# A change to a kernel

A Trainium2 kernel in raw Bass. Each change is traced through the code before it is run; then its result is given, and at the end why.

## The inputs

From the reference program:

~~~python
kernel_name = 'mk_gnn_resnorm_d4_gnn_r32_0fcd2e'
~~~

The reference program's inputs, by name, type and shape:

~~~text
x: float32 [3125, 128]
src: int32 [53125]
dst: int32 [53125]
edge_attr_64: float32 [53125, 64]
edge_weight: float32 [53125]
edge_weight1: float32 [53125, 1]
L0_gnn_W_lin: float32 [128, 128]
L0_gnn_b_lin: float32 [128]
L0_gnn_W_msg: float32 [128, 128]
L0_gnn_b_msg: float32 [128]
L0_gnn_W_upd: float32 [256, 128]
L0_gnn_b_upd: float32 [128]
L1_gnn_msg_W: float32 [2, 128, 257]
L1_gnn_msg_b: float32 [2, 128]
L1_gnn_gru_Wih: float32 [2, 384, 128]
L1_gnn_gru_Whh: float32 [2, 384, 128]
L1_gnn_gru_bih: float32 [2, 384]
L1_gnn_gru_bhh: float32 [2, 384]
L2_gnn_fw1: float32 [64, 128]
L2_gnn_fb1: float32 [128]
L2_gnn_fw2: float32 [128, 128]
L2_gnn_fb2: float32 [128]
L2_gnn_aw1: float32 [128, 128]
L2_gnn_ab1: float32 [128]
L2_gnn_aw2: float32 [128, 128]
L2_gnn_ab2: float32 [128]
L3_gnn_W1_l: float32 [128, 256]
L3_gnn_b1: float32 [256]
L3_gnn_W1_r: float32 [128, 256]
L3_gnn_W2_l: float32 [256, 128]
L3_gnn_b2: float32 [128]
L3_gnn_W2_r: float32 [256, 128]
~~~

## The kernel

This version passes the check below. Parts that the changes do not touch are left out, as marked.

~~~python
from contextlib import ExitStack
import concourse.bass as bass
from concourse import mybir
F32 = mybir.dt.float32
I32 = mybir.dt.int32
BF16 = mybir.dt.bfloat16
# ... lines 7 to 12 stand in the diff
D = 128
R = 64
NT = -(-N_NODES // P)
NP = NT * P
HALF = NP // 2
TE = 416
NB = NT + 1
G = 8
NS = -(-(TE + NB) // G) * G
REC = 132
NG = TE // G
# ... lines 24 to 33 stand in the diff
        def sb(name, shape, dt=F32):
            return ctx.enter_context(nc.sbuf_tensor(name, shape, dt))
        def sem(name):
            return ctx.enter_context(nc.semaphore(name))
        def dram(name, shape, dt=F32):
# ... lines 39 to 46 stand in the diff
        SIDE = sb("SIDE", [P, NB, D])
        BIG = sb("BIG", [P, U * NP])
        block = [BIG[:, u * NP:(u + 1) * NP] for u in range(U)]
        whole_side = SIDE[:, :, :].rearrange("p j f -> p (j f)")
        whole_res = RES[:, :, :].rearrange("p j f -> p (j f)")
        whole_x2 = X2[:, :, :].rearrange("p j f -> p (j f)")
        iota_i = whole_side[:, 0:NP].bitcast(I32)
        def area(base, at, n, copies, dt=F32):
            v = base[:, at:at + n * copies]
            v = v.bitcast(dt) if dt != F32 else v
            return v.rearrange("p (c n) -> p c n", c=copies)
# ... lines 58 to 80 left out
        gate_bias = sb("gate_bias", [1, 2, 4 * D])
# ... lines 82 to 88 stand in the diff
        W1_l, W1_r = sb("W1_l", [P, 2 * D]), sb("W1_r", [P, 2 * D])
# ... lines 90 to 92 left out
        ident = sb("ident", [P, P])
# ... lines 94 to 104 stand in the diff
        hi_f = sb("hi_f", [P, TE])
        cut = sb("cut", [P, TE])
        meta = sb("meta", [P, TE, 4])
# ... lines 108 to 110 left out
        tiles_i = sb("tiles_i", [P, NB], I32)
        tiles_s = sb("tiles_s", [P, NB], I32)
        tiles_f = sb("tiles_f", [P, NB])
# ... lines 114 to 120 stand in the diff
        bucket_i = sb("bucket_i", [P, NS], I32)
        H = G // 2
        attr = area(BIG, 0, G * P, 2)[0:R]
        pre = area(whole_res, 0, H * P, 2)
        mag = area(whole_res, 2 * H * P, H * P, 2)
        ex = area(whole_res, 4 * H * P, H * P, 2)
        lg = area(whole_x2, 0, H * P, 2)
# ... lines 128 to 141 stand in the diff
        x_s = sb("x_s", [P, D])
# ... lines 143 to 153 left out
        rstd = sb("rstd", [P, NT])
# ... lines 155 to 161 stand in the diff
                made[name] = sem(name)
            return made[name]
        def ge(eng, name, value):
            if not isinstance(value, int) or value > 0:
                eng.wait_ge(s(name), value)
        def rounds(eng, n, step):
# ... lines 168 to 173 stand in the diff
                n[0] = n[0] + 1
                ins.then_inc(s(name), 1)
                eng.wait_ge(s(name), n[0])
            return link
# ... lines 178 to 183 stand in the diff
            sp.dma_start(src_i, a["src"]).then_inc(s("src_in"), 16)
            sp.dma_start(dst_i, a["dst"]).then_inc(s("dst_in"), 16)
            sp.dma_start(dist, a["edge_weight"]).then_inc(s("dist_in"), 16)
            sp.dma_start(cut[:, :], a["edge_weight1"]).then_inc(s("weight_in"), 16)
            sp.dma_start(X[:, :, 0:D], a["x"].rearrange("(j p) f -> p j f", p=P)).then_inc(s("x_in"), 16)
            sp.wait_ge(s("zeros_set"), 1)
            for k in range(G):
                sp.dma_start(records.rearrange("(k p m) f -> k p (m f)", k=G, p=P)[k], zero_rows)\
                  .then_inc(s("records_cleared"), 16)
# ... lines 193 to 198 left out
            sp.wait_ge(s("pos_ready"), 1)
            rounds(sp, NG // 2, load_attr)
            for v in range(2):
# ... lines 202 to 225 stand in the diff
                stream(q)
            sp.wait_ge(s("L1b_x"), NT)
            sp.dma_start(x_rows.rearrange("(j p) f -> p j f", p=P), X[:, :, 0:D]).then_inc(s("x_rows_out"), 16)
# ... lines 229 to 240 left out
            sp.wait_ge(s("L3b_x"), NT)
            last = NT - 1
            sp.dma_start(out[0:last * P, :].rearrange("(j p) f -> p j f", p=P), X[:, 0:last, 0:D])\
              .then_inc(s("out_done"), 16)
            sp.dma_start(out[last * P:N_NODES, :], X[0:N_NODES - last * P, last, 0:D])\
              .then_inc(s("out_done"), 16)
            sp.wait_ge(s("out_done"), 32)
# ... lines 248 to 253 stand in the diff
            pool.affine_select(out=ident[:, :], in_=ident[:, :], compare_op=ALU.not_equal, fill=1.0, base=0,
                               pattern=[[-1, P]], channel_multiplier=1).then_inc(s("ident_set"), 1)
            pool.affine_select(out=before[:, :], in_=before[:, :], compare_op=ALU.is_ge, fill=0.0, base=-1,
                               pattern=[[1, P]], channel_multiplier=-1).then_inc(s("before_set"), 1)
            pool.wait_ge(s("records_cleared"), 16 * G)
# ... lines 259 to 294 left out
        def _(act):
            weights = [
# ... lines 297 to 302 left out
                (aw1[:, :], a["aw1"]), (ab1[:, :], a["ab1"]), (aw2[:, :], a["aw2"]), (ab2[:, :], a["ab2"]),
# ... lines 304 to 309 stand in the diff
            act.wait_ge(s("dist_clamped"), 1)
            act.activation(dist, picked, ACT.Sin, scale=-PI / CUTOFF, bias=half_pi[:, :]).then_inc(s("cosine"), 1)
            act.wait_ge(s("weights_in"), 16 * len(weights))
            nc.scalar.preload_act_table_set(EXP_AND_LN)
            def filter_functions(o):
                for m in range(4):
# ... lines 316 to 321 left out
                    act.wait_ge(s("ex_ready"), c + 1)
# ... lines 323 to 354 stand in the diff
                act.activation(row_s[0:1, :], bank[3][0:1, 2 * D:3 * D], ACT.Copy).then_inc(s("L0_turned_out"), 1)
                act.wait_ge(s("L0_h"), i + 1)
                act.activation(h_s[:, 0:D], bank[4][:, 0:D], ACT.Identity, bias=b_lin[:, :]).then_inc(s("L0_h_out"), 1)
                act.activation(h_s[:, D:2 * D], bank[4][:, D:2 * D], ACT.Copy).then_inc(s("L0_h_out"), 1)
            each_tile(l0)
            norm("L0")
            def l1(layer):
                def step(i):
                    act.wait_ge(s(f"{layer}_turned"), i + 1)
                    act.activation(t_s[:, :], bank[3][:, 0:3 * D], ACT.Copy).then_inc(s(f"{layer}_turned_out"), 1)
                    act.activation(row_s[:, :], bank[3][0:2, 3 * D:4 * D], ACT.Copy)\
                       .then_inc(s(f"{layer}_turned_out"), 1)
                    act.wait_ge(s(f"{layer}_agg"), i + 1)
                    act.activation(h_s[:, 0:D], bank[4][:, 0:D], ACT.Copy).then_inc(s(f"{layer}_agg_out"), 1)
                    act.wait_ge(s(f"{layer}_gates_in"), i + 1)
                    ge(act, layer + ("_res" if layer == "L1b" else "_x"), i)
                    act.activation(gates[:, :], bank[5][:, 0:2 * D], ACT.Sigmoid).then_inc(s(f"{layer}_gates"), 1)
                    act.wait_ge(s(f"{layer}_new_in"), i + 1)
                    act.activation(g_t[:, 2, :], g_t[:, 1, :], ACT.Tanh).then_inc(s(f"{layer}_new"), 1)
                return step
            each_tile(l1("L1a"))
            each_tile(l1("L1b"))
# ... lines 377 to 400 left out
        def _(dve):
            link = steps(dve, "dve_setup")
            dve.memset(zero_rows, 0.0).then_inc(s("zeros_set"), 1)
            for to, value in ((ones[:, :], 1.0), (ones_t[:, :], 1.0), (eps_t[:, :], EPS), (half_pi[:, :], PI / 2),
                              (half[:, :], 0.5), (X[:, :, D:D + 1], 1.0), (meta[:, :, 3:4], 0.0), (pos[:, :], 0.0)):
                dve.memset(to, value).then_inc(s("consts_set"), 1)
            dve.wait_ge(s("consts_set"), 8)
# ... lines 408 to 415 stand in the diff
                link(dve.tensor_scalar(hot, hi_f[:, :], iota_bucket[:, bass.ds(b, 1)], None, ALU.is_equal))
                link(dve.tensor_tensor_scan(scan, ones_t[:, :], hot, 0.0, ALU.mult, ALU.add))
# ... lines 418 to 436 left out
            link(dve.tensor_copy(tiles_f[:, :], tiles_s[:, :]))
# ... lines 438 to 447 stand in the diff
                    pos[:, :], onehot_all[:, bass.ds(b, 1), :].rearrange("p o t -> p (o t)"),
                    shift[:, bass.ds(b, 1)], pos[:, :], ALU.mult, ALU.add))
            dve.tensor_copy(pos_i[:, :], pos[:, :]).then_inc(s("pos_ready"), 1)
# ... lines 451 to 456 stand in the diff
                dve.tensor_tensor(rec[:, v, w * H:(w + 1) * H, 0:D],
                                  bank[2 + w].rearrange("p (k f) -> p k f", k=H),
                                  cut[:, bass.ds(c * H, H)].unsqueeze(2).to_broadcast([P, H, D]),
                                  ALU.mult).then_inc(s("rec_filter"), 1)
            def filter_vectors(o):
                for m in range(4):
                    c, w, v = 4 * o + m, m % 2, m // 2
                    dve.wait_ge(s("pre_ready"), c + 1)
# ... lines 465 to 474 stand in the diff
                    dve.scalar_tensor_tensor(soft[:, w, :], pre[:, w, :], 0.0, lg[:, w, :], ALU.max, ALU.add)\
# ... lines 476 to 535 stand in the diff
                        i = U * o + u
                        dve.tensor_scalar(tile_of(X, i), tile_of(RES, i), mean[:, bass.ds(i, 1)],
# ... lines 538 to 567 left out
            each_tile("L0", l0)
            def l1(layer, x, final):
                def step(i, sums):
                    link = steps(dve, f"{layer}_steps", (6 if final else 5) * i)
                    link(dve.tensor_copy(x_s[:, :], tile_of(x, i)))
                    link(dve.tensor_scalar(dx[:, :], tile_of(x, i), deg_w[:, bass.ds(i, 1), 1], None, ALU.mult))
                    link(dve.tensor_copy(dcol[:, 0:2], deg_w[:, bass.ds(i, 1), :].rearrange("p o c -> p (o c)")))
                    dve.tensor_copy(y_s[:, :], sums[:, 0:D]).then_inc(s(f"{layer}_taken"), 1)
                    dve.wait_ge(s(f"{layer}_gates"), i + 1)
                    dve.tensor_tensor(g_t[:, 0, :], gates[:, 0:D], bank[5][:, 3 * D:4 * D], ALU.mult)\
                       .then_inc(s(f"{layer}_gated"), 1)
                    dve.wait_ge(s(f"{layer}_gated"), i + 1)
                    dve.tensor_tensor(g_t[:, 1, :], g_t[:, 0, :], bank[5][:, 2 * D:3 * D], ALU.add)\
                       .then_inc(s(f"{layer}_new_in"), 1)
                    dve.wait_ge(s(f"{layer}_new"), i + 1)
                    link(dve.tensor_tensor(g_t[:, 3, :], tile_of(x, i), g_t[:, 2, :], ALU.subtract))
                    link(dve.tensor_tensor(g_t[:, 4, :], gates[:, D:2 * D], g_t[:, 3, :], ALU.mult))
                    if final:
                        link(dve.tensor_tensor(g_t[:, 3, :], g_t[:, 2, :], g_t[:, 4, :], ALU.add))
                        dve.tensor_tensor(tile_of(RES, i), tile_of(X, i), g_t[:, 3, :], ALU.add)\
                           .then_inc(s(f"{layer}_res"), 1)
                    else:
                        dve.tensor_tensor(tile_of(X2, i), g_t[:, 2, :], g_t[:, 4, :], ALU.add)\
                           .then_inc(s(f"{layer}_x"), 1)
# ... lines 592 to 594 left out
            each_tile("L1b", l1("L1b", X2, True))
# ... lines 596 to 650 left out
            def l3b(i, sums):
# ... lines 652 to 654 left out
                dve.tensor_tensor(tile_of(RES, i), y_s[:, :], tile_of(X, i), ALU.add).then_inc(s("L3b_res"), 1)
            each_tile("L3b", l3b)
        @blk.tensor
        def _(pe):
            pe.wait_ge(s("consts_set"), 8)
            pe.wait_ge(s("before_set"), 1)
            pe.wait_ge(s("ident_set"), 1)
            pe.wait_ge(s("counts_ready"), 1)
# ... lines 663 to 675 stand in the diff
                last.then_inc(s("filter_done"), 1)
            def filters(o):
                for m in range(4):
# ... lines 679 to 681 left out
# ... lines 682 to 719 stand in the diff
                def five(o):
                    for u in range(U):
                        i = U * o + u
                        pe.wait_ge(s(f"block_in{u}"), 16 * (q * NO + o + 1))
                        ge(pe, f"{layer}_taken", i - 1)
                        for k in range(len(stages) + 1):
                            for j in range(cuts[k], cuts[k + 1]):
                                last = pe.matmul(bank[u % 3][:, 0:width], block[u][:, j * P:(j + 1) * P],
                                                 x[:, j, 0:width], start=(j == 0), stop=(j == NT - 1),
                                                 skip_group_check=True)
# ... lines 730 to 757 left out
            def l1(layer, t, x):
                def turn(i):
                    pe.wait_ge(s(f"{layer}_taken"), i + 1)
                    pe.transpose(bank[3][:, 0:D], y_s[:, :], ident[:, :])
                    pe.transpose(bank[3][:, D:2 * D], dx[:, :], ident[:, :])
                    pe.transpose(bank[3][:, 2 * D:3 * D], x_s[:, :], ident[:, :])
                    pe.transpose(bank[3][0:2, 3 * D:4 * D], dcol[:, 0:2], ident[:, :]).then_inc(s(f"{layer}_turned"), 1)
# ... lines 765 to 770 left out
                def gate(i):
# ... lines 772 to 774 left out
                    pe.matmul(b5[:, 0:3 * D], h_s[:, 0:D], W_ih[:, t, :], start=True, stop=False,
                              skip_group_check=True)
                    pe.matmul(b5[:, 0:2 * D], xt, W_hh[:, t, 0:2 * D], start=False, stop=False, skip_group_check=True)
                    pe.matmul(b5[:, 3 * D:4 * D], xt, W_hh[:, t, 2 * D:3 * D], start=False, stop=False,
                              skip_group_check=True)
# ... lines 780 to 798 left out
            def l2(o):
# ... lines 800 to 810 left out
                for u in range(U):
                    to = flat[:, 4 * 512 + u * D:4 * 512 + (u + 1) * D]
                    pe.matmul(to, asp[:, u * D:(u + 1) * D], aw2[:, :], start=True, stop=False)
                    last = pe.matmul(to, ones[0:1, :], ab2[:, :], start=False, stop=True)
# ... lines 815 to 820 left out
            def l3_hidden(i):
                pe.wait_ge(s("L3a_turned_out"), i + 1)
                for c in range(2):
                    pe.matmul(bank[4][:, c * D:(c + 1) * D], W1_l[:, c * D:(c + 1) * D], t_s[:, 0:D],
                              start=True, stop=False)
                    last = pe.matmul(bank[4][:, c * D:(c + 1) * D], W1_r[:, c * D:(c + 1) * D], t_s[:, D:2 * D],
# ... lines 827 to 839 left out
def kernel(x, src, dst, edge_attr_64, edge_weight, edge_weight1, L0_gnn_W_lin, L0_gnn_b_lin, L0_gnn_W_msg,
# ... lines 841 to 856 left out
    laid = {
# ... lines 858 to 863 left out
        "wc_b": np.stack([msg_w[:, :, 2 * D], np.asarray(L1_gnn_msg_b)]),
# ... lines 865 to 871 stand in the diff
        "b2": np.concatenate([np.zeros_like(ab2), np.asarray(L3_gnn_b2).reshape(1, D)], axis=1),
# ... lines 873 to 883 left out
~~~

## The check

Each version is built for the chip and then run in the instruction-level simulator with its race detector on. The run must end, and the outputs must be finite and agree with the reference within bounds. A version can fail by a data race, a semaphore race, a deadlock, NaN or inf, wrong values, a read of memory that it has not written, or a refusal by the build. The simulator fills memory that was never written with NaN and refuses most reads of bytes that still belong to an earlier tile.

## Change 1, to the kernel above

~~~diff
--- before.py
+++ after.py
@@ -7,6 +7,7 @@
 F16 = mybir.dt.float16
 ALU = mybir.AluOpType
 ACT = mybir.ActivationFunctionType
+AX = mybir.AxisListType
 P = 128
 N_NODES = 3125
 N_EDGES = 53125
@@ -24,10 +25,19 @@
 SG = NS // G
 U = 5
 NO = NT // U
+CT = 4
+CW = CT * P
+NC = -(-NT // CT)
+KT = 4
+TT = NS // KT
+NPAIR = NC * NS
+RING = 4
+N_WEIGHTS = 26
 EPS = 1e-5
 PI = 3.141592653589793
 CUTOFF = 5.0
 EXP_AND_LN = "natural_log_exp_and_others"
+assert TT <= P and NS <= CW and CW <= 512 and HALF <= 2048
 assert P * TE >= N_EDGES and NO * U == NT and NG % 2 == 0 and SG % 2 == 0
 def build(nc, a, out):
     with ExitStack() as ctx:
@@ -39,8 +49,8 @@
             return nc.dram_tensor(name, shape, dt, kind="Internal").ap()
         records = dram("records", (NS * P, REC))
         x_rows = dram("x_rows", (NP, D))
-        by_source = dram("by_source", (NT, P, NP))
-        by_dest = dram("by_dest", (NT, P, NP))
+        by_source = dram("by_source", (NT, P, NC * CW))
+        by_dest = dram("by_dest", (NC * CT, P, NP))
         X = sb("X", [P, NT, REC])
         X2 = sb("X2", [P, NT, REC])
         RES = sb("RES", [P, NT, D])
@@ -82,7 +92,9 @@
         fw1 = sb("fw1", [R, D])
         fb1 = sb("fb1", [P, 1])
         fw2 = sb("fw2", [P, D])
-        fb2 = sb("fb2", [1, G // 2 * D])
+        fb2 = sb("fb2", [3, G // 2 * D])
+        fb2_parts = sb("fb2_parts", [3, G // 2 * D], BF16)
+        ones16 = sb("ones16", [3, P], BF16)
         aw1, aw2 = sb("aw1", [P, D]), sb("aw2", [P, D])
         ab1 = sb("ab1", [P, 1])
         ab2 = sb("ab2", [1, D])
@@ -94,11 +106,12 @@
         before = sb("before", [P, P])
         ones = sb("ones", [P, P])
         ones_t = sb("ones_t", [P, TE])
-        iota_node = sb("iota_node", [P, NP], F16)
+        iota_local = sb("iota_local", [P, CW], F16)
+        tile_at_i = sb("tile_at_i", [P, KT], I32)
+        tile_at = sb("tile_at", [P, KT])
         iota_one = sb("iota_one", [P, P])
         iota_one16 = sb("iota_one16", [P, P], BF16)
         iota_bucket = sb("iota_bucket", [P, 32])
-        iota_slot = BIG[:, 4 * NP + 2 * NS:4 * NP + 3 * NS]
         eps_t = sb("eps_t", [P, 1])
         half_pi = sb("half_pi", [P, 1])
         half = sb("half", [P, 1])
@@ -114,7 +127,6 @@
         tiles_n = sb("tiles_n", [P, NB])
         ends = sb("ends", [P, NB])
         starts = sb("starts", [P, NB])
-        starts_i = sb("starts_i", [P, NB], I32)
         shift0 = sb("shift0", [P, NB])
         shift = sb("shift", [P, NB])
         bucket_of = sb("bucket_of", [P, NS])
@@ -128,14 +140,46 @@
         soft = area(whole_x2, 2 * H * P, H * P, 2)
         rec = sb("rec", [P, 2, G, REC])
         idx = sb("idx", [P, 2, G], I32)
+        w_part = sb("w_part", [P, TE, 4], BF16)
+        w_rest = area(BIG, 2 * G * P, TE, 2)
+        row_in = area(BIG, 4 * G * P, H * P // 2, 2, BF16).rearrange("p c (k n) -> p c k n", k=H)
+        bucket_in = area(BIG, 5 * G * P, H * NB // 2, 2, BF16).rearrange("p c (k b) -> p c k b", k=H)
+        w_in = area(BIG, 6 * G * P, H * 3 * NB // 2, 2, BF16).rearrange("p c (k w b) -> p c k w b", k=H, w=3)
+        fb2_rest = area(BIG, 7 * G * P, H * D, 2)[0:3]
+        fb2_three = area(BIG, 8 * G * P, H * D // 2, 4, BF16)[0:3]
         smeta = sb("smeta", [P, NS, 4])
         col_f = sb("col_f", [P, NS])
         col_i = sb("col_i", [P, NS], I32)
-        w_part = sb("w_part", [P, NS, 4], BF16)
-        w_rest = area(BIG, 4 * NP, NS, 2)
-        row_hot = sb("row_hot", [P, 2, P], BF16)
-        node_hot = area(BIG, 2 * NP, NP // 2, 2, BF16)
-        wsum3 = sb("wsum3", [P, NT, 4])
+        wsum3 = sb("wsum3", [P, NT])
+        row_c, col_c = BIG[:, 6144:6144 + NS], BIG[:, 6144 + NS:6144 + 2 * NS]
+        iota_slot = BIG[:, 6144 + 2 * NS:6144 + 3 * NS]
+        at = 6144 + 3 * NS
+        row_t = area(BIG, at, KT * P // 2, 1, F16)[0:TT, 0, :]
+        col_t = area(BIG, at + KT * P // 2, KT * P // 2, 1, F16)[0:TT, 0, :]
+        col_next, col_valid, beyond = [BIG[0:TT, at + k * KT * P:at + (k + 1) * KT * P] for k in (1, 2, 3)]
+        pair_hot = area(BIG, at + 4 * KT * P, KT * NS // 2, 2, F16)[0:TT].rearrange("p c (k n) -> p c k n", k=KT)
+        many = sb("many", [TT, NC + 1, KT])
+        member = sb("member", [TT, KT, NC + 1])
+        start_hot = sb("start_hot", [TT, KT, NB])
+        first = sb("first", [TT, KT])
+        counted = sb("counted", [TT, KT])
+        below_end = sb("below_end", [TT, KT, NT])
+        members = sb("members", [TT, NC])
+        chunk_ends = sb("chunk_ends", [TT, NC])
+        chunk_starts = sb("chunk_starts", [TT, NC])
+        chunk_starts_i = sb("chunk_starts_i", [TT, NC], I32)
+        rank_a = sb("rank_a", [TT, KT, NC])
+        pair_rank = sb("pair_rank", [TT, KT, NC])
+        bounds_f = sb("bounds_f", [1, NC, NT])
+        bounds = sb("bounds", [1, 1 + NC * NT], I32)
+        pair_row = whole_side[:, 0:NPAIR]
+        pair_col = whole_x2[:, 0:NPAIR]
+        assert NPAIR <= NB * D and NPAIR <= NT * REC and at + 4 * KT * P + KT * NS <= U * NP
+        stripe = area(BIG, 0, CW, U)
+        turned = area(BIG, U * CW, CW, U)
+        node_hot = area(BIG, 2 * U * CW, CW // 2, RING, BF16)
+        row_hot = sb("row_hot", [P, RING, P], BF16)
+        assert 2 * U * CW + RING * CW // 2 <= 6144
         deg_w = sb("deg_w", [P, NT, 2])
         rdeg = sb("rdeg", [P, NT])
         y_s = sb("y_s", [P, D])
@@ -155,7 +199,6 @@
         PS = ctx.enter_context(nc.psum_tensor("PS", [P, 8, 512], F32))
         bank = [PS[:, k, :] for k in range(8)]
         flat = PS[:, :, :].rearrange("p k n -> p (k n)")
-        W_AT = NP
         made = {}
         def s(name):
             if name not in made:
@@ -168,6 +211,13 @@
             step(0)
             with eng.Fori(1, n) as o:
                 step(o)
+        def chunked(eng, step):
+            step(0, 0)
+            with eng.Fori(1, NO) as o:
+                step(0, o)
+            with eng.Fori(1, NC) as c:
+                with eng.Fori(0, NO) as o:
+                    step(c, o)
         def steps(eng, name, base=0):
             n = [base]
             def link(ins):
@@ -178,6 +228,7 @@
         def load(words, engine, low, high):
             return nc.values_load_multi_w_load_instructions(words, (engine,), min_val=low, max_val=high)[1]
         blk = ctx.enter_context(nc.Block())
+        NORMED = ("L0", "L1b", "L2", "L3b")
         DENSE = ("L0", "L1a", "L1b", "L3a", "L3b")
         @blk.sync
         def _(sp):
@@ -202,24 +253,27 @@
                 sp.wait_ge(s(f"scattered{v}"), 16 * TE // 2)
             sp.dma_start(smeta[:, :, :], records.rearrange("(t p) f -> p t f", p=P)[:, :, D:REC])\
               .then_inc(s("smeta_in"), 16)
-            with sp.Fori(0, NO) as o:
+            def store(c, o):
                 for u in range(U):
                     i = U * o + u
-                    sp.wait_ge(s("stripe_out"), 2 * i + 2)
-                    sp.dma_start(by_dest[:, :, bass.ds(i * P, P)].rearrange("j p n -> p j n"),
-                                 block[0].rearrange("p (j n) -> p j n", n=P)).then_inc(s("stripe_stored"), 16)
-                    sp.wait_ge(s("turned_out"), 2 * i + 2)
-                    sp.dma_start(by_source[bass.ds(i, 1)].rearrange("o p n -> p (o n)"),
-                                 block[1]).then_inc(s("turned_stored"), 16)
-            sp.wait_ge(s("stripe_stored"), 16 * NT)
-            sp.wait_ge(s("turned_stored"), 16 * NT)
+                    k = NT * c + i
+                    sp.wait_ge(s("stripe_out"), k + 1)
+                    sp.dma_start(by_dest[bass.ds(c * CT, CT), :, bass.ds(i * P, P)].rearrange("j p n -> p j n"),
+                                 stripe[:, u, :].rearrange("p (j n) -> p j n", n=P)).then_inc(s(f"stripe_stored{u}"), 16)
+                    sp.wait_ge(s("turned_out"), k + 1)
+                    sp.dma_start(by_source[bass.ds(i, 1), :, bass.ds(c * CW, CW)].rearrange("o p n -> p (o n)"),
+                                 turned[:, u, :]).then_inc(s(f"turned_stored{u}"), 16)
+            chunked(sp, store)
+            for u in range(U):
+                sp.wait_ge(s(f"stripe_stored{u}"), 16 * NC * NO)
+                sp.wait_ge(s(f"turned_stored{u}"), 16 * NC * NO)
             def stream(q):
                 source = by_dest if DENSE[q].startswith("L3") else by_source
                 def load_blocks(o):
                     for u in range(U):
                         i = U * o + u
                         ge(sp, "tile_sums", q * NT + i + 1 - U)
-                        sp.dma_start(block[u], source[bass.ds(i, 1)].rearrange("o p n -> p (o n)"))\
+                        sp.dma_start(block[u], source[bass.ds(i, 1), :, 0:NP].rearrange("o p n -> p (o n)"))\
                           .then_inc(s(f"block_in{u}"), 16)
                 rounds(sp, NO, load_blocks)
             for q in range(3):
@@ -248,6 +302,7 @@
         @blk.gpsimd
         def _(pool):
             pool.iota(iota_i, [[1, NP]], base=-HALF, channel_multiplier=0).then_inc(s("iota_set"), 1)
+            pool.iota(tile_at_i[:, :], [[TT, KT]], base=0, channel_multiplier=1).then_inc(s("iota_set"), 1)
             pool.memset(ident[:, :], 0.0).then_inc(s("pool_filled"), 1)
             pool.memset(before[:, :], 1.0).then_inc(s("pool_filled"), 1)
             pool.wait_ge(s("pool_filled"), 2)
@@ -304,6 +359,7 @@
                 (W1_l[:, :], a["W1_l"]), (W1_r[:, :], a["W1_r"]), (b1[:, :], a["b1"]),
                 (W2[:, :, :], a["W2"]), (b2[:, :], a["b2"]),
             ]
+            assert len(weights) == N_WEIGHTS
             for to, of in weights:
                 act.dma_start(to, of).then_inc(s("weights_in"), 16)
             act.wait_ge(s("consts_set"), 8)
@@ -323,32 +379,37 @@
                     act.activation(lg[:, w, :], ex[:, w, :], ACT.Ln, scale=0.5, bias=half[:, :])\
                        .then_inc(s("lg_ready"), 1)
             rounds(act, NG // 2, filter_functions)
-            act.wait_ge(s("starts_ready"), 1)
-            def stripes(o):
+            act.wait_ge(s("bounds_ready"), 1)
+            begins = load(chunk_starts_i[0:1, :], mybir.EngineType.Activation, 0, NPAIR - NS)
+            for c in range(NC):
+                act.wait_ge(s("pairs_listed"), c + 1)
+                ge(act, "pair_rows_out", c)
+                act.activation(pair_row[:, bass.ds(begins[c], NS)], bank[4 + 2 * (c % 2)][:, 0:NS], ACT.Copy)\
+                   .then_inc(s("pair_rows_out"), 1)
+            def out_turned(c, o, u):
+                k = NT * c + U * o + u
+                ge(act, f"turned_stored{u}", 16 * (NO * c + o))
+                act.wait_ge(s("turned"), k + 1)
+                act.activation(turned[:, u, :], bank[U + u % 3], ACT.Copy).then_inc(s("turned_out"), 1)
+            def stripes(c, o):
+                ends_at = load(bounds[0:1, bass.ds(NT * c + U * o + 1, U)], mybir.EngineType.Activation, 1, NPAIR)
                 for u in range(U):
-                    i = U * o + u
-                    end = act.value_load(starts_i[0:1, bass.ds(i + 1, 1)], min_val=1, max_val=NS)
-                    ge(act, "stripe_stored", 16 * i)
-                    ge(act, "turned", i)
-                    act.wait_ge(s("hot_used"), end)
-                    act.activation(block[0][:, 0:4 * 512], flat[:, 0:4 * 512], ACT.Copy).then_inc(s("stripe_out"), 1)
-                    act.activation(block[0][:, 4 * 512:NP], flat[:, 4 * 512:NP], ACT.Copy).then_inc(s("stripe_out"), 1)
-                    act.activation(wsum3[:, bass.ds(i, 1), 0:3].rearrange("p o c -> p (o c)"),
-                                   flat[:, W_AT:W_AT + 3], ACT.Copy).then_inc(s("wsum_out"), 1)
-                    ge(act, "turned_stored", 16 * i)
-                    act.wait_ge(s("turned"), i + 1)
-                    act.activation(block[1][:, 0:4 * 512], flat[:, 0:4 * 512], ACT.Copy).then_inc(s("turned_out"), 1)
-                    act.activation(block[1][:, 4 * 512:NP], flat[:, 4 * 512:NP], ACT.Copy).then_inc(s("turned_out"), 1)
-            rounds(act, NO, stripes)
+                    ge(act, f"stripe_stored{u}", 16 * (NO * c + o))
+                    act.wait_ge(s("hot_used"), ends_at[u])
+                    act.activation(stripe[:, u, :], bank[u], ACT.Copy).then_inc(s("stripe_out"), 1)
+                    if u:
+                        out_turned(c, o, u - 1)
+                out_turned(c, o, U - 1)
+            chunked(act, stripes)
             def each_tile(step):
                 def five(o):
                     for u in range(U):
                         step(U * o + u)
                 rounds(act, NO, five)
             def norm(layer):
-                act.wait_ge(s(f"{layer}_var"), 1)
+                act.wait_ge(s("norm_var"), NORMED.index(layer) + 1)
                 act.activation(std[:, :], var[:, 3, :], ACT.Sqrt, scale=0.25, bias=eps_t[:, :])\
-                   .then_inc(s(f"{layer}_std"), 1)
+                   .then_inc(s("norm_std"), 1)
             def l0(i):
                 act.wait_ge(s("L0_turned"), i + 1)
                 act.activation(t_s[:, 0:2 * D], bank[3][:, 0:2 * D], ACT.Copy).then_inc(s("L0_turned_out"), 1)
@@ -408,8 +469,12 @@
             dve.wait_ge(s("src_in"), 16)
             link(dve.tensor_scalar(hi_i, src_i, 7, None, ALU.arith_shift_right))
             link(dve.tensor_copy(hi_f[:, :], hi_i))
-            dve.wait_ge(s("iota_set"), 1)
+            dve.wait_ge(s("iota_set"), 2)
             link(dve.tensor_copy(iota_bucket[:, :], iota_i[:, HALF:HALF + 32]))
+            link(dve.tensor_copy(iota_local[:, :], iota_i[:, HALF:HALF + CW]))
+            link(dve.tensor_copy(iota_one[:, :], iota_i[:, HALF + 1:HALF + 1 + P]))
+            link(dve.tensor_copy(iota_one16[:, :], iota_i[:, HALF + 1:HALF + 1 + P]))
+            link(dve.tensor_copy(tile_at[:, :], tile_at_i[:, :]))
             def rank(b):
                 link = steps(dve, "rank_steps", 5 * b)
                 hot = onehot_all[:, bass.ds(b, 1), :].rearrange("p o t -> p (o t)")
@@ -438,10 +503,9 @@
             link(dve.tensor_scalar(tiles_n[:, :], tiles_f[:, :], 1.0, None, ALU.max))
             link(dve.tensor_tensor_scan(ends[:, :], ones_t[:, 0:NB], tiles_n[:, :], 0.0, ALU.mult, ALU.add))
             link(dve.tensor_tensor(starts[:, :], ends[:, :], tiles_n[:, :], ALU.subtract))
-            link(dve.tensor_copy(starts_i[:, :], starts[:, :]))
             link(dve.tensor_scalar(shift0[:, :], starts[:, :], float(P), -1.0, ALU.mult, ALU.add))
-            link(dve.tensor_tensor(shift[:, :], bank[0][:, 0:NB], shift0[:, :], ALU.add))
-            dve.tensor_copy(starts_i[:, :], starts[:, :]).then_inc(s("starts_ready"), 1)
+            dve.tensor_tensor(shift[:, :], bank[0][:, 0:NB], shift0[:, :], ALU.add).then_inc(s("starts_ready"), 1)
+            dve.wait_ge(s("starts_ready"), 1)
             with dve.Fori(0, NB) as b:
                 link_b = steps(dve, "pos_steps", b)
                 link_b(dve.scalar_tensor_tensor(
@@ -451,6 +515,24 @@
             dve.wait_ge(s("cosine"), 1)
             link(dve.tensor_scalar(scan, dist, 1.0, 0.5, ALU.add, ALU.mult))
             link(dve.tensor_tensor(cut[:, :], scan, inside, ALU.mult))
+            dve.wait_ge(s("records_cleared"), 16 * G)
+            link(dve.tensor_copy(w_part[:, :, 0], meta[:, :, 2]))
+            link(dve.tensor_tensor(w_rest[:, 0, :], meta[:, :, 2], w_part[:, :, 0], ALU.subtract))
+            link(dve.tensor_copy(w_part[:, :, 1], w_rest[:, 0, :]))
+            link(dve.tensor_tensor(w_rest[:, 1, :], w_rest[:, 0, :], w_part[:, :, 1], ALU.subtract))
+            link(dve.tensor_copy(w_part[:, :, 2], w_rest[:, 1, :]))
+            dve.wait_ge(s("weights_in"), 16 * N_WEIGHTS)
+            dve.wait_ge(s("ident_set"), 1)
+            link(dve.memset(ones16[:, :], 1.0))
+            link(dve.tensor_copy(fb2_three[:, 0, :], fb2[:, :]))
+            link(dve.tensor_tensor(fb2_rest[:, 0, :], fb2[:, :], fb2_three[:, 0, :], ALU.subtract))
+            link(dve.tensor_copy(fb2_three[:, 1, :], fb2_rest[:, 0, :]))
+            link(dve.tensor_tensor(fb2_rest[:, 1, :], fb2_rest[:, 0, :], fb2_three[:, 1, :], ALU.subtract))
+            link(dve.tensor_scalar(fb2_three[:, 2, :], fb2_three[:, 0, :], ident[0:3, 0:1], None, ALU.mult))
+            link(dve.scalar_tensor_tensor(fb2_three[:, 3, :], fb2_three[:, 1, :], ident[0:3, 1:2], fb2_three[:, 2, :],
+                                          ALU.mult, ALU.add))
+            dve.scalar_tensor_tensor(fb2_parts[:, :], fb2_rest[:, 1, :], ident[0:3, 2:3], fb2_three[:, 3, :],
+                                     ALU.mult, ALU.add).then_inc(s("bias_parts"), 1)
             def scale_filter(c, m):
                 w, v = m % 2, m // 2
                 dve.wait_ge(s("filter_done"), c + 1)
@@ -465,10 +547,22 @@
                     ge(dve, "ex_ready", c - 1)
                     dve.scalar_tensor_tensor(mag[:, w, :], pre[:, w, :], -1.0, pre[:, w, :], ALU.mult, ALU.min)\
                        .then_inc(s("mag_ready"), 1)
+                    ge(dve, "weights_summed", c - 1)
+                    dve.tensor_tensor(row_in[:, w, :, :], iota_one16[:, :].unsqueeze(1).to_broadcast([P, H, P]),
+                                      meta[:, bass.ds(c * H, H), 0:1].to_broadcast([P, H, P]), ALU.is_equal)\
+                       .then_inc(s("weights_placed"), 1)
+                    dve.tensor_tensor(bucket_in[:, w, :, :], iota_bucket[:, 0:NB].unsqueeze(1).to_broadcast([P, H, NB]),
+                                      hi_f[:, bass.ds(c * H, H)].unsqueeze(2).to_broadcast([P, H, NB]), ALU.is_equal)\
+                       .then_inc(s("buckets_in"), 1)
                     if m or not isinstance(o, int):
                         scale_filter(c - 1, (m - 1) % 4)
+                    dve.wait_ge(s("buckets_in"), c + 1)
+                    dve.tensor_tensor(w_in[:, w, :, :, :], bucket_in[:, w, :, :].unsqueeze(2).to_broadcast([P, H, 3, NB]),
+                                      w_part[:, bass.ds(c * H, H), 0:3].unsqueeze(3).to_broadcast([P, H, 3, NB]),
+                                      ALU.mult).then_inc(s("weights_placed"), 1)
                     if w == 0:
                         ge(dve, f"scattered{v}", o * (16 * G))
+                        dve.sem_inc(s("dve_turns"), 1)
                         dve.tensor_copy(rec[:, v, :, D:REC], meta[:, bass.ds(c * H, G), :]).then_inc(s("rec_data"), 1)
                     dve.wait_ge(s("lg_ready"), c + 1)
                     ge(dve, "filter_done", c - 1)
@@ -476,60 +570,104 @@
                        .then_inc(s("soft_ready"), 1)
             rounds(dve, NG // 2, filter_vectors)
             scale_filter(2 * NG - 1, 3)
-            link(dve.tensor_copy(iota_node[:, :], iota_i))
-            link(dve.tensor_copy(iota_one[:, :], iota_i[:, HALF + 1:HALF + 1 + P]))
-            link(dve.tensor_copy(iota_one16[:, :], iota_i[:, HALF + 1:HALF + 1 + P]))
+            dve.wait_ge(s("weights_summed"), 2 * NG)
+            link(dve.tensor_copy(deg_w[:, :, 0], bank[4][:, 0:NT]))
+            link(dve.tensor_tensor(wsum3[:, :], deg_w[:, :, 0], bank[4][:, NB:NB + NT], ALU.add))
+            link(dve.tensor_tensor(deg_w[:, :, 0], wsum3[:, :], bank[4][:, 2 * NB:2 * NB + NT], ALU.add))
             link(dve.tensor_copy(iota_slot, iota_i[:, HALF:HALF + NS]))
             link(dve.memset(bucket_of[:, :], 0.0))
             for b in range(NB - 1):
                 link(dve.scalar_tensor_tensor(bucket_of[:, :], iota_slot, ends[:, b:b + 1], bucket_of[:, :],
                                               ALU.is_ge, ALU.add))
             link(dve.tensor_copy(bucket_i[:, :], bucket_of[:, :]))
-            dve.wait_ge(s("weights_in"), 16 * 26)
             for t in range(2):
                 link(dve.tensor_tensor(gate_bias[:, t, 0:2 * D], b_ih[:, t, 0:2 * D], b_hh[:, t, 0:2 * D], ALU.add))
                 link(dve.tensor_copy(gate_bias[:, t, 2 * D:3 * D], b_ih[:, t, 2 * D:3 * D]))
                 link(dve.tensor_copy(gate_bias[:, t, 3 * D:4 * D], b_hh[:, t, 2 * D:3 * D]))
+            for k in range(KT):
+                link(dve.tensor_scalar(start_hot[:, k, :], starts[0:TT, :], tile_at[0:TT, k:k + 1], None, ALU.is_equal))
+                link(dve.tensor_scalar(below_end[:, k, :], ends[0:TT, 0:NT], tile_at[0:TT, k:k + 1], None, ALU.is_gt))
+            link(dve.tensor_reduce(first[:, :], start_hot[:, :, :], AX.X, ALU.max))
+            link(dve.tensor_scalar(counted[:, :], tile_at[0:TT, :], starts[0:TT, NT:NT + 1], None, ALU.is_lt))
+            link(dve.memset(many[:, :, :], 0.0))
             dve.wait_ge(s("smeta_in"), 16)
-            link(dve.tensor_scalar(col_f[:, :], smeta[:, :, 1], -float(HALF), None, ALU.add))
-            link(dve.tensor_copy(w_part[:, :, 0], smeta[:, :, 2]))
-            link(dve.tensor_tensor(w_rest[:, 0, :], smeta[:, :, 2], w_part[:, :, 0], ALU.subtract))
-            link(dve.tensor_copy(w_part[:, :, 1], w_rest[:, 0, :]))
-            link(dve.tensor_tensor(w_rest[:, 1, :], w_rest[:, 0, :], w_part[:, :, 1], ALU.subtract))
-            link(dve.tensor_copy(w_part[:, :, 2], w_rest[:, 1, :]))
+            link(dve.tensor_copy(row_c, smeta[:, :, 0]))
+            dve.tensor_copy(col_c, smeta[:, :, 1]).then_inc(s("slots_split"), 1)
             dve.tensor_copy(col_i[:, :], smeta[:, :, 1]).then_inc(s("slot_tables"), 1)
-            def one_hots(t, r):
-                ge(dve, "hot_used", t - 1)
-                dve.tensor_scalar(node_hot[:, r, :] if isinstance(t, int) else
+            dve.wait_ge(s("slots_turned"), 1)
+            link(dve.tensor_copy(row_t, bank[0][0:TT, :]))
+            link(dve.tensor_scalar(col_t, bank[1][0:TT, :], -float(HALF), None, ALU.add))
+            link(dve.tensor_scalar(col_next, bank[1][0:TT, :], 1.0, None, ALU.add))
+            link(dve.scalar_tensor_tensor(col_valid, row_t, 0.0, col_next, ALU.is_gt, ALU.mult))
+            for c in range(NC):
+                link(dve.tensor_scalar(beyond, col_valid, float(c * CW), None, ALU.is_gt))
+                link(dve.tensor_reduce(many[:, c, :], beyond.rearrange("p (k n) -> p k n", k=KT), AX.X, ALU.add))
+            link(dve.tensor_tensor(member[:, :, 0:NC].rearrange("p k c -> p c k"), many[:, 0:NC, :],
+                                   many[:, 1:NC + 1, :], ALU.is_gt))
+            link(dve.tensor_tensor(member[:, :, 0:NC], member[:, :, 0:NC],
+                                   first[:, :].unsqueeze(2).to_broadcast([TT, KT, NC]), ALU.max))
+            link(dve.tensor_tensor(member[:, :, 0:NC], member[:, :, 0:NC],
+                                   counted[:, :].unsqueeze(2).to_broadcast([TT, KT, NC]), ALU.mult))
+            dve.memset(bounds[:, 0:1], 0).then_inc(s("members_ready"), 1)
+            dve.wait_ge(s("pairs_ranked"), 1)
+            link(dve.tensor_copy(members[:, :], bank[2][0:TT, 32:32 + NC]))
+            link(dve.tensor_tensor_scan(chunk_ends[:, :], ones_t[0:TT, 0:NC], members[:, :], 0.0, ALU.mult, ALU.add))
+            link(dve.tensor_tensor(chunk_starts[:, :], chunk_ends[:, :], members[:, :], ALU.subtract))
+            link(dve.tensor_copy(chunk_starts_i[:, :], chunk_starts[:, :]))
+            link(dve.tensor_tensor(bounds_f[:, :, :], bank[3][0:1, 0:NC * NT].rearrange("p (c i) -> p c i", c=NC),
+                                   chunk_starts[0:1, :].unsqueeze(2).to_broadcast([1, NC, NT]), ALU.add))
+            link(dve.tensor_copy(bounds[:, 1:1 + NC * NT], bounds_f[:, :, :].rearrange("p c i -> p (c i)")))
+            link(dve.scalar_tensor_tensor(rank_a[:, :, :], bank[2][0:TT, 0:32].rearrange("p (k c) -> p k c", k=KT)[:, :, 0:NC],
+                                          1.0, member[:, :, 0:NC], ALU.add, ALU.mult))
+            dve.tensor_scalar(pair_rank[:, :, :], rank_a[:, :, :], -1.0, None, ALU.add).then_inc(s("bounds_ready"), 1)
+            dve.wait_ge(s("bounds_ready"), 1)
+            begins = load(chunk_starts_i[0:1, :], mybir.EngineType.DVE, 0, NPAIR - NS)
+            def pair_cols(c):
+                dve.wait_ge(s("pairs_listed"), c + 1)
+                ge(dve, "pair_cols_out", c)
+                dve.tensor_scalar(pair_col[:, bass.ds(begins[c], NS)], bank[5 + 2 * (c % 2)][:, 0:NS],
+                                  float(HALF - c * CW), None, ALU.add).then_inc(s("pair_cols_out"), 1)
+            for c in range(NC):
+                ge(dve, "pairs_listed", c - 1)
+                for k in range(KT):
+                    dve.tensor_scalar(pair_hot[:, c % 2, k, :], iota_local[0:TT, 0:NS], pair_rank[:, k, c:c + 1], None,
+                                      ALU.is_equal).then_inc(s("pairs_hot"), 1)
+                if c:
+                    pair_cols(c - 1)
+            pair_cols(NC - 1)
+            dve.wait_ge(s("pair_cols_out"), NC)
+            dve.wait_ge(s("pair_rows_out"), NC)
+            def one_hots(q, r):
+                ge(dve, "hot_used", q - (RING - 1))
+                dve.tensor_scalar(node_hot[:, r, :] if isinstance(q, int) else
                                   node_hot[:, bass.ds(r, 1), :].rearrange("p o n -> p (o n)"),
-                                  iota_node[:, :], col_f[:, bass.ds(t, 1)], None, ALU.is_equal)\
+                                  iota_local[:, :], pair_col[:, bass.ds(q, 1)], None, ALU.is_equal)\
                    .then_inc(s("hot_ready"), 1)
-                dve.tensor_scalar(row_hot[:, r, :] if isinstance(t, int) else
+                dve.tensor_scalar(row_hot[:, r, :] if isinstance(q, int) else
                                   row_hot[:, bass.ds(r, 1), :].rearrange("p o n -> p (o n)"),
-                                  iota_one16[:, :], smeta[:, bass.ds(t, 1), 0], None, ALU.is_equal)\
+                                  iota_one16[:, :], pair_row[:, bass.ds(q, 1)], None, ALU.is_equal)\
                    .then_inc(s("hot_ready"), 1)
-            one_hots(0, 0)
-            one_hots(1, 1)
-            used_tiles = dve.value_load(starts_i[0:1, NT:NT + 1], min_val=NT, max_val=NS)
-            with dve.Fori(2, used_tiles) as t:
-                one_hots(t, t % 2)
-            dve.wait_ge(s("wsum_out"), NT)
-            link(dve.tensor_tensor(wsum3[:, :, 3], wsum3[:, :, 0], wsum3[:, :, 1], ALU.add))
-            link(dve.tensor_tensor(deg_w[:, :, 0], wsum3[:, :, 3], wsum3[:, :, 2], ALU.add))
+            for q in range(RING):
+                one_hots(q, q)
+            all_pairs = load(bounds[0:1, NC * NT:NC * NT + 1], mybir.EngineType.DVE, NC * NT, NPAIR)[0]
+            with dve.Fori(RING, all_pairs) as q:
+                one_hots(q, q % RING)
+            dve.wait_ge(s("stripe_out"), NC * NT)
             def tile_of(T, i):
                 return T[:, bass.ds(i, 1), 0:D].rearrange("p o f -> p (o f)")
             def statistics(i):
                 return dve.bn_stats(stats[:, bass.ds(i, 1), :].rearrange("p o f -> p (o f)"), tile_of(RES, i))
             def norm(layer):
-                link = steps(dve, f"{layer}_norm")
+                n = NORMED.index(layer)
+                link = steps(dve, "norm_steps", 6 * n)
                 link(dve.tensor_tensor(var[:, 0, :], stats[:, :, 1], stats[:, :, 4], ALU.subtract))
                 link(dve.tensor_tensor(var[:, 1, :], var[:, 0, :], var[:, 0, :], ALU.mult))
                 link(dve.tensor_tensor(var[:, 2, :], stats[:, :, 2], stats[:, :, 5], ALU.add))
                 dve.scalar_tensor_tensor(var[:, 3, :], var[:, 2, :], 4.0 / D, var[:, 1, :], ALU.mult, ALU.add)\
-                   .then_inc(s(f"{layer}_var"), 1)
+                   .then_inc(s("norm_var"), 1)
                 link(dve.tensor_tensor(var[:, 0, :], stats[:, :, 1], stats[:, :, 4], ALU.add))
                 link(dve.tensor_scalar(mean[:, :], var[:, 0, :], 0.5, None, ALU.mult))
-                dve.wait_ge(s(f"{layer}_std"), 1)
+                dve.wait_ge(s("norm_std"), n + 1)
                 link(dve.reciprocal(rstd[:, :], std[:, :]))
                 with dve.Fori(0, NO) as o:
                     for u in range(U):
@@ -663,13 +801,14 @@
             pe.matmul(bank[0][:, 0:NB], before[:, :], counts[:, :], start=True, stop=True)
             pe.matmul(bank[0][:, 32:32 + NB], ones[:, :], counts[:, :], start=True, stop=True)\
               .then_inc(s("ranks_before"), 1)
-            pe.wait_ge(s("weights_in"), 16 * 26)
+            pe.wait_ge(s("weights_in"), 16 * N_WEIGHTS)
+            pe.wait_ge(s("bias_parts"), 1)
             pe.wait_ge(s("starts_ready"), 1)
             def second(c, m):
                 w = m % 2
                 pe.wait_ge(s("soft_ready"), c + 1)
                 ge(pe, "rec_filter", c - 1)
-                pe.matmul(bank[2 + w], ones[0:1, :], fb2[:, :], start=True, stop=False)
+                pe.matmul(bank[2 + w], ones16[:, :], fb2_parts[:, :], start=True, stop=False)
                 for k in range(H):
                     last = pe.matmul(bank[2 + w][:, k * D:(k + 1) * D], soft[:, w, k * P:(k + 1) * P], fw2[:, :],
                                      start=False, stop=(k == H - 1))
@@ -682,38 +821,75 @@
                     ge(pe, "pre_ready", c - 1)
                     pe.matmul(bank[w], fw1[:, :], attr[:, v, w * H * P:(w + 1) * H * P], start=True, stop=True)\
                       .then_inc(s("hidden_done"), 1)
+                    pe.wait_ge(s("weights_placed"), 2 * c + 2)
+                    for k in range(H):
+                        last = pe.matmul(bank[4][:, 0:3 * NB], row_in[:, w, k, :],
+                                         w_in[:, w, k, :, :].rearrange("p w b -> p (w b)"),
+                                         start=(isinstance(c, int) and c == 0 and k == 0), stop=True,
+                                         skip_group_check=True)
+                    last.then_inc(s("weights_summed"), 1)
                     if m or not isinstance(o, int):
                         second(c - 1, (m - 1) % 4)
             rounds(pe, NG // 2, filters)
             second(2 * NG - 1, 3)
             pe.wait_ge(s("rec_filter"), 2 * NG)
-            stripe_cuts = [(k * 512, min(512, NP - k * 512)) for k in range(-(-NP // 512))]
-            def count(t, first):
-                r = t % 2
-                pe.wait_ge(s("hot_ready"), 2 * t + 2)
-                for at, n in stripe_cuts:
-                    pe.matmul(flat[:, at:at + n], row_hot[:, bass.ds(r, 1), :].rearrange("p o n -> p (o n)"),
-                              node_hot[:, bass.ds(r, 1), at:at + n].rearrange("p o n -> p (o n)"),
-                              start=first, stop=True, skip_group_check=True)
-                pe.matmul(flat[:, W_AT:W_AT + 3], row_hot[:, bass.ds(r, 1), :].rearrange("p o n -> p (o n)"),
-                          w_part[:, bass.ds(t, 1), 0:3].rearrange("p o c -> p (o c)"),
-                          start=False, stop=True, skip_group_check=True).then_inc(s("hot_used"), 1)
-            def buckets(o):
+            pe.wait_ge(s("slots_split"), 1)
+            for k in range(KT):
+                pe.transpose(bank[0][0:TT, k * P:(k + 1) * P], row_c[:, k * TT:(k + 1) * TT], ident[:, :])
+                last = pe.transpose(bank[1][0:TT, k * P:(k + 1) * P], col_c[:, k * TT:(k + 1) * TT], ident[:, :])
+            last.then_inc(s("slots_turned"), 1)
+            pe.wait_ge(s("members_ready"), 1)
+            for k in range(KT):
+                for before_k in range(k):
+                    pe.matmul(bank[2][0:TT, 8 * k:8 * k + NC], ones[0:TT, 0:TT], member[:, before_k, 0:NC],
+                              start=(before_k == 0), stop=False)
+                pe.matmul(bank[2][0:TT, 8 * k:8 * k + NC], before[0:TT, 0:TT], member[:, k, 0:NC],
+                          start=(k == 0), stop=True)
+            for k in range(KT):
+                pe.matmul(bank[2][0:TT, 32:32 + NC], ones[0:TT, 0:TT], member[:, k, 0:NC],
+                          start=(k == 0), stop=(k == KT - 1))
+            for c in range(NC):
+                for k in range(KT):
+                    last = pe.matmul(bank[3][0:1, c * NT:(c + 1) * NT], member[:, k, c:c + 1], below_end[:, k, :],
+                                     start=(k == 0), stop=(k == KT - 1))
+            last.then_inc(s("pairs_ranked"), 1)
+            for c in range(NC):
+                pe.wait_ge(s("pairs_hot"), KT * (c + 1))
+                ge(pe, "pair_rows_out", c - 1)
+                ge(pe, "pair_cols_out", c - 1)
+                for of, to in ((row_t, bank[4 + 2 * (c % 2)]), (col_t, bank[5 + 2 * (c % 2)])):
+                    for k in range(KT):
+                        last = pe.matmul(to[:, 0:NS], of[:, k * P:(k + 1) * P], pair_hot[:, c % 2, k, :],
+                                         start=(k == 0), stop=(k == KT - 1))
+                last.then_inc(s("pairs_listed"), 1)
+            pe.wait_ge(s("pair_rows_out"), NC)
+            pe.wait_ge(s("pair_cols_out"), NC)
+            def count(q, u, starting):
+                r = q % RING
+                pe.wait_ge(s("hot_ready"), 2 * q + 2)
+                pe.matmul(bank[u], row_hot[:, bass.ds(r, 1), :].rearrange("p o n -> p (o n)"),
+                          node_hot[:, bass.ds(r, 1), :].rearrange("p o n -> p (o n)"),
+                          start=starting, stop=True, skip_group_check=True).then_inc(s("hot_used"), 1)
+            def turn(c, o, u):
+                k = NT * c + U * o + u
+                pe.wait_ge(s("stripe_out"), k + 1)
+                ge(pe, "turned_out", k - 1)
+                for j in range(CT):
+                    last = pe.transpose(bank[U + u % 3][:, j * P:(j + 1) * P], stripe[:, u, j * P:(j + 1) * P],
+                                        ident[:, :])
+                last.then_inc(s("turned"), 1)
+            def buckets(c, o):
+                cuts = load(bounds[0:1, bass.ds(NT * c + U * o, U + 1)], mybir.EngineType.PE, 0, NPAIR)
                 for u in range(U):
-                    i = U * o + u
-                    start = pe.value_load(starts_i[0:1, bass.ds(i, 1)], min_val=0, max_val=NS - 1)
-                    end = pe.value_load(starts_i[0:1, bass.ds(i + 1, 1)], min_val=1, max_val=NS)
-                    ge(pe, "turned_out", 2 * i)
-                    count(start, True)
-                    with pe.Fori(start + 1, end) as t:
-                        count(t, False)
-                    pe.wait_ge(s("stripe_out"), 2 * i + 2)
-                    pe.wait_ge(s("wsum_out"), i + 1)
-                    for j in range(NT):
-                        last = pe.transpose(flat[:, j * P:(j + 1) * P], block[0][:, j * P:(j + 1) * P], ident[:, :])
-                    last.then_inc(s("turned"), 1)
-            rounds(pe, NO, buckets)
-            pe.wait_ge(s("turned_out"), 2 * NT)
+                    ge(pe, "stripe_out", NT * c + U * (o - 1) + u + 1)
+                    count(cuts[u], u, True)
+                    with pe.Fori(cuts[u] + 1, cuts[u + 1]) as q:
+                        count(q, u, False)
+                    if u:
+                        turn(c, o, u - 1)
+                turn(c, o, U - 1)
+            chunked(pe, buckets)
+            pe.wait_ge(s("turned_out"), NC * NT)
             def dense(q, x, width, stages):
                 layer = DENSE[q]
                 cuts = [NT * k // (len(stages) + 1) for k in range(len(stages) + 2)]
@@ -865,7 +1041,7 @@
         "W_ih": np.asarray(L1_gnn_gru_Wih).transpose(2, 0, 1), "W_hh": np.asarray(L1_gnn_gru_Whh).transpose(2, 0, 1),
         "b_ih": np.asarray(L1_gnn_gru_bih)[None], "b_hh": np.asarray(L1_gnn_gru_bhh)[None],
         "fw1": L2_gnn_fw1, "fb1": col(L2_gnn_fb1), "fw2": L2_gnn_fw2,
-        "fb2": np.tile(np.asarray(L2_gnn_fb2), G // 2)[None],
+        "fb2": np.tile(np.asarray(L2_gnn_fb2), (3, G // 2)),
         "aw1": L2_gnn_aw1, "ab1": col(L2_gnn_ab1), "aw2": L2_gnn_aw2, "ab2": ab2,
         "W1_l": L3_gnn_W1_l, "W1_r": L3_gnn_W1_r, "b1": col(L3_gnn_b1, 2),
         "W2": np.concatenate([halves(L3_gnn_W2_l), halves(L3_gnn_W2_r)], axis=2),
~~~

### Trace

1. The diff, in order.
   - Header: AX, CT=4, CW=512, NC, KT=4, TT, NPAIR, RING=4, N_WEIGHTS=26, asserts.
   - DRAM: by_source and by_dest reshaped to chunks of 512 columns.
   - SBUF: fb2 [3,512], fb2_parts, ones16, iota_local, tile_at; iota_node, starts_i, old node_hot removed; BIG re-carved (w_rest, row_in, bucket_in, w_in, fb2_rest, fb2_three, pair tables, stripe, turned); pair_row in SIDE, pair_col in X2.
   - Helpers: chunked, NORMED.
   - sync: store per (c,o,u); per-u store semaphores.
   - gpsimd: second iota.
   - scalar: pair_row copies, banks 0-4 and 5-7 evacuated; norm semaphores shared.
   - vector setup: starts_ready moved to the shift write, three-part weights and bias, bias_parts.
   - vector filter loop: row_in, bucket_in, w_in, weights_placed, buckets_in, dve_turns.
   - vector after it: degrees from bank 4, pair ranking, one_hots per pair.
   - tensor: bf16 bias matmul, weight sums in bank 4 with weights_placed/weights_summed, pair ranking, count/turn per chunk.
   - host: fb2 tiled to three rows.

2. Constants. NT=ceil(3125/128)=25, NP=3200, NB=26, NS=448, NG=52, NO=5, NC=7, TT=112, NPAIR=3136. The assert holds: 112<=128, 448<=512, 1600<=2048. Final carve: at=6144+1344=7488, plus 4*512=2048 gives 9536, plus 1792 gives 11328, below 16000. Ring: 2*2560+4*256=6144, exactly the bound. All fit.

3. BIG during the filter phase, in fp32 columns. attr 0-2048, w_rest 2048-2880, row_in 4096-4608, bucket_in 5120-5224, w_in 6144-6456, fb2_rest 7168-8192, fb2_three 8192-9216. No two overlap. The earlier tenants of BIG lie in left-out lines; `dve.wait_ge(s("records_cleared"), 16 * G)` precedes the first of the new BIG writes shown there, which covers a zero_rows tenant.

4. Bias parts. Does fb2 reach DVE before it is read? `dve.wait_ge(s("weights_in"), 16 * N_WEIGHTS)` stands before it, and ident_set is waited for too. Row 0 keeps the high part, row 1 the middle, row 2 the rest through ident columns 0, 1, 2; ones16[3,128] then sums three rows. PE waits bias_parts. Arithmetic is right, and the operands are legal: bf16 from SBUF, fp32 into PSUM.

5. starts_ready. Previously it was raised by the last starts_i copy; now by the shift write, which reads bank[0]. PE waits starts_ready before the filter matmul into bank[0], so that read is finished. Closed.

6. Weight sums, WAR side. At trip c, DVE does `ge(dve, "weights_summed", c - 1)` before rewriting slot c%2. Slot user c-2 has then raised weights_summed to c-1. Closed. In PSUM, bank 4 gets start=True only at c=0, k=0, over columns 0-77; by the Trainium skill's PSUM page that clears the bits and overwrites, and later matmuls add. Sums are well formed if the loop runs.

7. Does the filter loop run? The two queues side by side, each in program order.
   DVE at trip c: wait pre_ready c+1; mag; row_in `.then_inc(s("weights_placed"), 1)`; bucket_in; `if m or not isinstance(o, int): scale_filter(c - 1, ...)`; wait buckets_in; w_in `.then_inc(s("weights_placed"), 1)`; then the wait for lg_ready and soft.
   PE at trip c: hidden matmul; `pe.wait_ge(s("weights_placed"), 2 * c + 2)`; four sums; weights_summed; `if m or ...: second(c - 1, ...)`.
   scale_filter begins with `dve.wait_ge(s("filter_done"), c + 1)` on its argument, and second ends with `last.then_inc(s("filter_done"), 1)`.

8. Trip c=0 (o=0, m=0). DVE: row_in makes weights_placed 1; scale_filter is skipped; w_in makes it 2. PE: hidden, wait for 2 passes, four sums, weights_summed=1; second is skipped. DVE goes on to soft(0), soft_ready=1. No obstacle.

9. Trip c=1 (o=0, m=1). PE: issues hidden(1), then waits weights_placed >= 4. DVE: mag(1); `ge(weights_summed, 0)` is empty; row_in(1) makes weights_placed 3; bucket_in(1) makes buckets_in 2; then scale_filter(0) waits filter_done >= 1. The fourth weights_placed increment belongs to w_in(1), which stands behind that wait on DVE. The first filter_done increment belongs to second(0), which stands behind the weights_placed wait on PE.

10. Can anything break the cycle? Could PE run second(0) early? The Trainium skill's TensorE page lets only LDWEIGHTS be pulled ahead, while MATMULs stay in program order, and a wait in the queue ahead of second(0) blocks it. Could weights_placed reach 4 from elsewhere? Only two printed increments exist per trip, both on DVE. Could filter_done be raised elsewhere? Only second raises it in the printed lines. ACT cannot help: it raises ex-, lg-side counters only. Before the diff, PE went straight from hidden(1) to second(0), needing only soft_ready 1, so the loop passed; the new wait is what closes the cycle. Values frozen: weights_placed 3, filter_done 0, hidden_done 2, soft_ready 1.

11. Is something met sooner? Setup on DVE is linked op by op; iota_set is now waited at 2, matching the two iotas. w_in's operands have three free dims [4,3,26], which fits the three 3-D patterns that the Trainium skill gives for that form. dve_turns is raised and never waited, harmless. The norm names were merged, which by itself lowers the semaphore count, though the diff also adds names, such as the per-u store semaphores.

12. Later places, briefly. Chunk evacuation: stripe waits hot_used and its own store, turned waits its own store, count(u) waits stripe_out of five tiles earlier; turn waits turned_out k-1, so bank U+u%3 is free after three tiles, except at the step from u=4 to u=0: banks 5,6,7,5,6 then 5; k-2 was bank 5 and turned_out k-1 covers it. Those hold, but are not reached.

13. Weighing: the cycle of step 9 is met at the second trip on every schedule. The forecast is a hang, with PE waiting on weights_placed and DVE on filter_done.

Verdict before the run: it deadlocks (chance of passing: 3 in 100).

### Result

The version deadlocked.

~~~text
DeadlockException: Deadlock detected!
simulate(): machine quiescent with 34 timeline(s) still parked — deadlock:
  core 0 I-1065: parked on SemWait { wait: SyncWait { sync_type: semaphore, id: 110, ant_name: Some("hidden_done"), wait_mode: sem_ge_imm, wait_value: Some(3), wait_reg: None }, receive_overhead_ns: 4 }
  core 0 I-2112: parked on SemWait { wait: SyncWait { sync_type: semaphore, id: 211, ant_name: Some("filter_done"), wait_mode: sem_ge_imm, wait_value: Some(1), wait_reg: None }, receive_overhead_ns: 7 }
  core 0 I-5614: parked on SemWait { wait: SyncWait { sync_type: semaphore, id: 208, ant_name: Some("weights_placed"), wait_mode: sem_ge_imm, wait_value: Some(4), wait_reg: None }, receive_overhead_ns: 29 }
[cut]
~~~

## Trying a fix

Step 9 found it: PE's I-5614 waits for weights_placed 4, DVE's I-2112 for filter_done 1; hidden_done 3 is a follower. Running second(c - 1) before PE's weights_placed wait cuts the circle and keeps DVE's work between buckets_in and its wait.

~~~diff
--- before.py
+++ after.py
@@ -822,4 +822,6 @@
                     pe.matmul(bank[w], fw1[:, :], attr[:, v, w * H * P:(w + 1) * H * P], start=True, stop=True)\
                       .then_inc(s("hidden_done"), 1)
+                    if m or not isinstance(o, int):
+                        second(c - 1, (m - 1) % 4)
                     pe.wait_ge(s("weights_placed"), 2 * c + 2)
                     for k in range(H):
@@ -829,6 +831,4 @@
                                          skip_group_check=True)
                     last.then_inc(s("weights_summed"), 1)
-                    if m or not isinstance(o, int):
-                        second(c - 1, (m - 1) % 4)
             rounds(pe, NG // 2, filters)
             second(2 * NG - 1, 3)
~~~

second(c - 1) needs soft_ready c from the preceding DVE trip, so filter_done reaches c, scale_filter passes and w_in raises weights_placed to 2 * c + 2. The next row_in follows the next hidden matmul through pre_ready, hence that wait. No count or space total changes. The main risk is a second fault in the pair ranking or chunk code, which has not yet run; its printed handshakes appear sound. Chance of passing: 85 in 100.

The patched version passed the check.

The run confirms that moving `second(c - 1, (m - 1) % 4)` ends the deadlock; the patched version was not run on a chip. The patch cures the fault and keeps the whole change, but gives up placing the bank 4 sums before `second`. Moving `w_in` ahead of `scale_filter` on DVE is another place to mend, which was not run. The forecast's order "through pre_ready" rests on left-out lines that likely raise it after `hidden_done`.

## Why change 1 failed

The deciding rule, from the code, is that neither in-order queue may wait for an increment that the other issues only behind a wait for work that this one issues only after its own wait. Before the change PE went from the hidden matmul to `second`, which at trip c=1 needed only `soft_ready` from the trip before. A chip run (not run) would hang too: the Trainium skill's page on debugging hangs names unsatisfiable semaphore waits as a cause, and its TensorE page keeps MATMULs in program order.

The trace in hindsight. Step 9 decided it, and the message bears it out. Steps 8 and 9, on which the verdict rests, hold. Step 10's claim that the scalar engine raises only "ex-, lg-side counters" is too narrow: the printed DVE loop only waits for pre_ready, so the scalar engine likely raises it in left-out lines; pre_ready has no part in the cycle. Step 3 leans on left-out lines for the earlier tenants of BIG. Step 12 names one reuse of a turned bank after two tiles, but bank 6 at u=1 is another; the wait for turned_out k-1 covers it too. The trace named no second fault. The patched version's pass settles for the simulator the later places in step 12, which the failing run did not reach; on a chip they are not run.

To carry over. When a new wait is put into a software-pipelined loop between two engines, run the second trip on both queues side by side and check that the increment it needs does not stand behind a wait for work that this queue issues only after the new wait.
